# A change to a kernel

A Trainium2 kernel in raw Bass. Each change is traced through the code before it is run; then its result is given, and at the end why.

## The inputs

The reference program's inputs, by name, type and shape:

~~~text
L0_attn_x: float32 [16, 512, 128]
L0_attn_W_in: float32 [128, 512]
L0_attn_W_xp: float32 [256, 129]
L0_attn_W_B: float32 [64, 256]
L0_attn_W_C: float32 [64, 256]
L0_attn_W_out: float32 [256, 128]
L0_attn_D: float32 [256]
L0_attn_A_log: float32 []
L0_ffn_Wg: float32 [8, 128]
L0_ffn_ln_scale: float32 [8, 128]
L0_ffn_ln_bias: float32 [8, 128]
L0_ffn_W1: float32 [8, 128, 32]
L0_ffn_b1: float32 [8, 32]
L0_ffn_W2: float32 [8, 32, 128]
L0_ffn_b2: float32 [8, 128]
L1_attn_Wq: float32 [1024, 128]
L1_attn_Wk: float32 [1024, 128]
L1_attn_Wv: float32 [128, 128]
L1_attn_Wdl: float32 [192, 128]
L1_attn_Wdt: float32 [16, 128]
L1_attn_Wout: float32 [128, 128]
L1_attn_A_log: float32 [16]
L1_attn_dt_bias: float32 [16]
L1_attn_Lp: float32 [16, 12]
L1_attn_ln_g: float32 [128]
L1_attn_ln_b: float32 [128]
L1_ffn_wf: float32 [128, 128]
L1_ffn_uf: float32 [128, 128]
L1_ffn_bf: float32 [128]
L1_ffn_wi: float32 [128, 128]
L1_ffn_ui: float32 [128, 128]
L1_ffn_bi: float32 [128]
L1_ffn_wc: float32 [128, 128]
L1_ffn_uc: float32 [128, 128]
L1_ffn_bc: float32 [128]
L1_ffn_wo: float32 [128, 128]
L1_ffn_uo: float32 [128, 128]
L1_ffn_bo: float32 [128]
L1_ffn_in_c: float32 [128]
~~~

## The kernel

This version passes the check below. Parts that the changes do not touch are left out, as marked.

~~~python
import numpy as np
B, T, D = 16, 512, 128
TILES = T // 128
INNER, STATE = 256, 64
E, HID = 8, 32
H, HS, HD = 16, 64, 8
LEVELS = 10
CHUNK = 32
NODES = 32
EPS = 1e-5
BIG = 1e30
def _weight_columns():
# ... lines 13 to 32 left out
def build(nc, x, weights, consts, out):
# ... lines 34 to 40 left out
    with ExitStack() as ctx:
        def sb(name, cols, dt=fp32, rows=128):
            return ctx.enter_context(nc.sbuf_tensor(name, [rows, cols], dt))
# ... lines 44 to 55 left out
        def k(name, a=0, b=None, rows=128):
            at, width = cat[name]
            return K[0:rows, at + a:at + (width if b is None else b)]
        def tile(t, n, width=128):
            return t[:, n * width:(n + 1) * width]
        ident = k("ident")
# ... lines 62 to 64 left out
        Gh = sb("Gh", H * 128, fp32r)
        Gl = sb("Gl", H * 128, fp32r)
        GT = sb("GT", H * 128)
# ... lines 68 to 71 left out
        neg_a1 = sb("neg_a1", H)
# ... lines 73 to 107 left out
        VDW = 432
        vdw = sb("vdw", TILES * VDW)
        lam = sb("lam", TILES * 160)
        x1Th = sb("x1Th", T, fp32r)
# ... lines 112 to 118 stand in the diff
        nodesT = sb("nodesT", TILES * 512)
        lam_own = sb("lam_own", 64 * 6)
        member = sb("member", NODES)
        left_t = sb("left_t", 128)
# ... lines 123 to 133 left out
        dts = pair[:, 0:10 * 64]
# ... lines 135 to 150 left out
        P1 = [psum(f"p1_{n}") for n in range(5)]
        names = """ident_loaded front_loaded products_loaded consts_loaded heads_loaded loaded folded setup_ps setup_ev bias_ready G_ps G_ready Gh_ready Gl_ready gates_xh_ready gates_xl_ready
            x_loaded st0_ready mv0_ready ln0_steps r0_ready vr_steps q0_ready rr_ready xn_ready xh_ready
            xnT_ps xhT_ps xnT_ready xhT_ready logit_ps top1_steps ohT_ready delta_ps sp0_steps delta_ready decay0_ready
            xi0_ps xi1_ps xi0_ready xi1_ready b0_ps b1_ps bx0_ready bx1_ready h0_ready h1_ready
            c0_ps c1_ps ch0_ready ch1_ready yd0_ready yd1_ready z0_ps z1_ps th0_ready th1_ready
# ... lines 157 to 164 stand in the diff
            cp_ps cp_ready end_loaded0 end_loaded1 end_loaded2 end_sum end_tanh end_add end_pool_add end_stored""".split()
        R = {n: sem(n) for n in names}
        def later(i, n=0):
            return not (isinstance(i, int) and i == 0 and n == 0)
        def view(ap, spec, **sizes):
            return ap.rearrange(spec, **sizes)
        def spread(ap, shape):
            return ap.broadcast_to(shape)
# ... lines 173 to 175 left out
        def schedule(eng, first, stages, last):
            first()
# ... lines 178 to 182 left out
        def _(sp):
            def first():
                load_x(0)
                heads, rest, front = wat["Wq"][0], cat["sel6"][0], wat["Wvdw"][0]
                sp.dma_start(K[:, 0:rest], consts[:, 0:rest]).then_inc(R["ident_loaded"], 16)
                sp.dma_start(W[:, 0:front], weights[:, 0:front]).then_inc(R["front_loaded"], 16)
                sp.dma_start(gx[:, 0:heads - kept], weights[:, kept:heads]).then_inc(R["products_loaded"], 16)
                sp.dma_start(K[:, rest:cwidth], consts[:, rest:cwidth]).then_inc(R["consts_loaded"], 16)
                sp.dma_start(gx[:, heads - kept:wwidth - kept], weights[:, heads:wwidth]).then_inc(R["heads_loaded"], 16)
# ... lines 192 to 221 left out
            def last():
# ... lines 223 to 229 left out
                sp.wait_ge(R["r_ps"], 4 * B)
                load(1, (9, 13), (0, 0))
                sp.wait_ge(R["nodes_ready"], B)
                load(2, (0, 0), (13, 14))
                sp.wait_ge(R["m_ps"], 4 * B)
# ... lines 235 to 242 left out
                for half in range(2):
                    sp.wait_ge(R["end_add"], B - POOL_ADDS + 1 + half)
# ... lines 245 to 248 left out
        def _(pe):
# ... lines 250 to 293 left out
            def first():
# ... lines 295 to 391 left out
            def turn_x1(j):
# ... lines 393 to 397 left out
                for n in range(TILES):
                    mm = pe.transpose(tile(P1[0], n), tile(xn1, n), ident)
# ... lines 400 to 411 left out
            def heads(i, a, b):
                for h in range(a, b):
                    if h < 4:
                        pe.wait_ge(R["vdw_ready"], 4 * i + h + 1)
                    else:
                        pe.wait_ge(R["gx_copied"], 16 * i + h - 2)
                    if h == 0:
                        pe.wait_ge(R["x1Tl_ready"], i + 1)
                    if not later(i) and h % 8 == 0:
                        pe.wait_ge(R["Gl_ready"], h // 8 + 1)
                    pe.matmul(head_bank(h)[:, :], tile(Gl, h), x1Th[:, :], start=True, stop=False)
                    pe.matmul(head_bank(h)[:, :], tile(Gh, h), x1Tl[:, :], start=False, stop=False)
                    pe.matmul(head_bank(h)[:, :], tile(Gh, h), x1Th[:, :], start=False, stop=True).then_inc(R["gx_ps"], 1)
            def running_sums(i):
# ... lines 426 to 428 left out
                for n in range(1, TILES):
                    mm = pe.matmul(P1[2][:, H * n:64], spread(ones[:, 0:1], [128, 128]), g[:, 0:64 - H * n],
                                   start=False, stop=(n == TILES - 1))
# ... lines 432 to 443 stand in the diff
                pe.wait_ge(R["gx_copied"], 16 * i + 15)
                for n in range(TILES):
                    if n == 2:
                        pe.wait_ge(R["gx_copied"], 16 * i + 16)
# ... lines 448 to 451 left out
                    if n % 2 == 1:
                        low_mm.then_inc(R["r_ps"], 1)
                high_mm.then_inc(R["r_ps"], 1)
                pe.wait_ge(R["r_copied"], 4 * i + 1)
# ... lines 456 to 458 left out
                pe.matmul(tile(P1[3], 2), tile(xn1, 1), vp[:, at[1] + 256:at[1] + 384], start=False, stop=True)\
                    .then_inc(R["r_ps"], 1)
            def node_matrices(i):
                pe.wait_ge(R["r_copied"], 4 * i + 4)
                if not later(i):
                    pe.wait_ge(R["G_ready"], 8)
                for g in range(4):
                    if g == 3:
                        pe.wait_ge(R["m_copied"], 4 * i + 1)
# ... lines 468 to 473 left out
                    mm.then_inc(R["m_ps"], 1)
            def pair_scores(i, n):
                if n == 0:
                    if later(i):
                        pe.wait_ge(R["ob_ready"], i)
                    pe.wait_ge(R["gx_copied"], 16 * i + 16)
                else:
                    pe.wait_ge(R["w_ready"], 4 * i + n)
                for c in range(4):
                    mm = pe.matmul(P1[1][32 * c:32 * c + 32, :], x1T[:, 128 * n + 32 * c:128 * n + 32 * c + 32],
                                   view(gx[:, :], "p (h t) -> p h t", h=H)[:, :, 128 * n + 32 * c:128 * n + 32 * c + 32],
                                   start=True, stop=True)
# ... lines 486 to 492 stand in the diff
                pe.matmul(P1[2][:, :], k("left"), tile(nodesT, n, 512), start=True, stop=True).then_inc(R["lam_ps"], 1)
            def levels(i, n):
                pe.wait_ge(R["m_copied"], 4 * i + 4)
# ... lines 496 to 506 left out
            def chunk_values(i, n):
                if n > 0:
                    pe.wait_ge(R["ym_ready"], 4 * i + n)
                pe.wait_ge(R["m_copied"], 4 * i + 4)
                pe.wait_ge(R["w_ready"], 4 * i + n + 1)
                pe.wait_ge(R["vbd_ready"], i + 1)
                for g in range(4):
                    at = 512 * n + 128 * g
                    mm = pe.matmul(tile(P1[3], g), pair[:, at:at + 128], vbd[:, at:at + 128], start=True, stop=True)
# ... lines 516 to 525 left out
            def turn_out(i):
                pe.wait_ge(R["w_ready"], 4 * i + 4)
                pe.wait_ge(R["yt_ready"], 4 * i + 4)
                for n in range(TILES):
                    mm = pe.transpose(tile(P1[1], n), tile(yt, n), ident)
# ... lines 531 to 638 left out
            def last():
# ... lines 640 to 642 left out
                pe.wait_ge(R["gx_copied"], H * i + 1)
# ... lines 644 to 668 left out
        def _(act):
# ... lines 670 to 679 left out
            def fold_heads(order, m):
                act.wait_ge(R["G_ps"], order + 1)
                act.activation(tile((pair, GT)[m % 2], m // 2, 512), P1[(0, 1, 3, 4)[order % 4]][:, :], ACT.Copy,
                               scale=HS ** -0.5).then_inc(R["G_ready"], 1)
            def heads_high_part():
                act.wait_ge(R["G_ready"], 4)
                for half in range(2):
                    act.activation(tile(Gh, half, 1024), tile(pair, half, 1024), ACT.Copy).then_inc(R["Gh_ready"], 1)
            def first():
# ... lines 689 to 691 left out
                act.activation(neg_a0[:, :], w("A0"), ACT.Exp).then_inc(R["setup_ev"], 1)
# ... lines 693 to 721 left out
                act.activation(neg_a1[:, :], w("A1"), ACT.Exp).then_inc(R["setup_ev"], 1)
# ... lines 723 to 730 left out
            def rstd0(j):
# ... lines 732 to 735 left out
                act.activation(sm0[:, 4:8], sm0[:, 0:4], ACT.Exp, scale=-0.5).then_inc(R["r0_ready"], 1)
                act.wait_ge(R["vr_steps"], 2 * j + 2)
                act.activation(sm0[:, 16:20], sm0[:, 12:16], ACT.Ln, bias=EPS).then_inc(R["ln0_steps"], 1)
                act.wait_ge(R["ln0_steps"], 2 * j + 2)
                act.activation(sm0[:, 20:24], sm0[:, 16:20], ACT.Exp, scale=-0.5).then_inc(R["q0_ready"], 1)
# ... lines 741 to 750 left out
            def delta(j):
# ... lines 752 to 754 left out
                act.activation(sp0[:, :], P0[0][:, :], ACT.Abs).then_inc(R["sp0_steps"], 1)
                act.wait_ge(R["sp0_steps"], 3 * j + 1)
                act.activation(sp0[:, :], sp0[:, :], ACT.Exp, scale=-1.0).then_inc(R["sp0_steps"], 1)
                act.wait_ge(R["sp0_steps"], 3 * j + 2)
                act.activation(sp0[:, :], sp0[:, :], ACT.Ln, bias=1.0).then_inc(R["sp0_steps"], 1)
            def decay(j):
                act.wait_ge(R["delta_ready"], j + 1)
                act.activation(decay0[:, :], decay0[:, :], ACT.Exp, scale=neg_a0[:, 0:1]).then_inc(R["decay0_ready"], 1)
# ... lines 763 to 768 left out
            def gate_tanh(j, q):
# ... lines 770 to 772 left out
                act.activation(tile(th, q, T), P0[1 + q][:, :], ACT.Tanh, scale=0.5).then_inc(R[f"th{q}_ready"], 1)
# ... lines 774 to 779 left out
            def rstd(i, mv, sm, ready, ln, done):
# ... lines 781 to 784 left out
                act.activation(sm[:, 4:8], sm[:, 0:4], ACT.Exp, scale=-0.5).then_inc(R[done], 1)
# ... lines 786 to 797 left out
            def values(i):
                if later(i):
                    act.wait_ge(R["vbd_ready"], i)
                if later(i):
                    act.wait_ge(R["vp_ready"], i)
# ... lines 803 to 808 left out
            def heads(i, a, b):
                for h in range(a, b):
                    if h == 0:
                        if later(i):
                            act.wait_ge(R["s_ps"], 4 * i)
                    act.wait_ge(R["gx_ps"], 16 * i + h + 1)
                    act.activation(tile(gx, h, T), head_bank(h)[:, :], ACT.Copy).then_inc(R["gx_copied"], 1)
            def gate_logs(i):
                act.wait_ge(R["dt_in"], i + 1)
                act.activation(dts[:, 64:128], dts[:, 0:64], ACT.Abs).then_inc(R["dt_act"], 1)
                act.wait_ge(R["dt_act"], 3 * i + 1)
                act.activation(dts[:, 128:192], dts[:, 64:128], ACT.Exp, scale=-1.0).then_inc(R["dt_act"], 1)
                act.wait_ge(R["dt_act"], 3 * i + 2)
                act.activation(dts[:, 192:256], dts[:, 128:192], ACT.Ln, bias=1.0).then_inc(R["dt_act"], 1)
            def lam_logs(i):
                if later(i):
                    act.wait_ge(R["nodes_ready"], i)
                if later(i):
                    act.wait_ge(R["alpha_steps"], 2 * i)
                act.wait_ge(R["vdw_ready"], 4 * i + 4)
                act.activation(view(lam[:, :], "p (k c) -> p k c", k=TILES),
                               view(vdw[:, :], "p (k c) -> p k c", k=TILES)[:, :, 128:288], ACT.Abs)\
                    .then_inc(R["lam_steps"], 1)
                act.wait_ge(R["lam_steps"], 3 * i + 1)
                act.activation(lam[:, :], lam[:, :], ACT.Exp, scale=-1.0).then_inc(R["lam_steps"], 1)
                act.wait_ge(R["lam_steps"], 3 * i + 2)
                act.activation(lam[:, :], lam[:, :], ACT.Ln, bias=1.0).then_inc(R["lam_steps"], 1)
            def own_values(i):
# ... lines 837 to 840 left out
                for c in range(4):
                    p = slice(32 * c, 32 * c + 32)
                    cp = act.activation(view(vbd[p, :], "p (n g c v) -> p n g c v", n=TILES, g=4, c=4)[:, :, :, c],
# ... lines 844 to 862 stand in the diff
                    act.wait_ge(R["ob_ready"], i)
                    act.wait_ge(R["c_ready"], B if isinstance(i, int) else i)
                for n in range(a, b):
                    cols = 384 if n == 3 else 512
                    act.wait_ge(R["r_ps"], 4 * i + n + 1)
                    act.activation(rs[:, 512 * n:512 * n + cols], P1[(3, 0, 4, 3)[n]][:, 0:cols], ACT.Copy)\
                        .then_inc(R["r_copied"], 1)
            def node_matrices(i):
                act.wait_ge(R["nodesT_ready"], i + 1)
                for g in range(4):
                    act.wait_ge(R["m_ps"], 4 * i + g + 1)
# ... lines 874 to 877 left out
                    cp.then_inc(R["m_copied"], 1)
# ... lines 879 to 881 left out
            def recurrence(i, n):
                ps, done = (("f_ps", "tf_ready"), ("i_ps", "ti_ready"), ("g_ps", "tg_ready"))[n]
                act.wait_ge(R[ps], i + 1)
                act.activation((tf, ti, tg)[n][:, :], P0[n][:, :], ACT.Tanh, bias=w("gate_b", n, n + 1),
                               scale=(0.5, 0.5, 1.0)[n]).then_inc(R[done], 1)
# ... lines 887 to 891 left out
            def stages(i, j):
# ... lines 893 to 896 left out
                if i is not None:
                    heads(i, 0, 2)
                    gate_logs(i)
                    heads(i, 2, 4)
                if j is not None:
                    turned_n(j)
                if i is not None:
                    heads(i, 4, 5)
                if j is not None:
                    turned_h(j)
                if i is not None:
                    heads(i, 5, 6)
                    lam_logs(i)
                if i is not None:
                    heads(i, 6, 8)
                if j is not None:
# ... lines 913 to 920 stand in the diff
                    heads(i, 12, 14)
                if j is not None:
                    decay(j)
                if i is not None:
# ... lines 925 to 933 stand in the diff
                gelus()
                if j is not None:
                    gate_tanh(j, 0)
# ... lines 937 to 953 left out
            def last():
# ... lines 955 to 959 left out
                heads(i, 0, 4)
                exps()
                recurrence(i, 0)
                recurrence(i, 1)
# ... lines 964 to 975 stand in the diff
                for b in range(B):
                    end_tanh(b)
                project_out(i)
                logs()
                rstd2(i)
            schedule(act, first, stages, last)
        @block.vector
        def _(dve):
            steps = [0]
            def step(ins):
                steps[0] += 1
# ... lines 987 to 994 stand in the diff
                w1 = view(w("W1"), "p (e h) -> p e h", e=E)
                step(dve.tensor_tensor(w1, w1, spread(w("lns").unsqueeze(2), [128, E, HID]), ALU.mult))
                step(dve.tensor_scalar(w("Wout0"), w("Wout0"), 0.5, None, ALU.mult))
            def expert_sums():
                b2 = w("b2", rows=32)
                part, rest = th[0:32, 0:128], th[0:32, 128:256]
                step(dve.memset(th[0:32, 256:384], 0.0))
                for n in range(3):
                    step(dve.tensor_copy(b2_b[:, :], b2 if n == 0 else rest))
                    step(dve.tensor_copy(part, b2_b[:, :]))
                    if n < 2:
                        step(dve.tensor_tensor(rest, b2 if n == 0 else rest, part, ALU.subtract))
                    step(dve.scalar_tensor_tensor(th[0:32, 256:384], part, k("b2_part", n, n + 1, 32), th[0:32, 256:384],
                                                  ALU.mult, ALU.add))
                step(dve.tensor_copy(b2_b[:, :], th[0:32, 256:384]))
            def later_weights():
                step(dve.tensor_tensor_scan(upto[:, :], spread(ones[:, 0:1], [128, 128]), ident, 0.0, ALU.mult, ALU.add))
                dve.wait_ge(R["loaded"], 16)
                dl = w("Wvdw", 128, 288)
                step(dve.tensor_tensor(dl, dl, w("Lp"), ALU.mult))
                step(dve.tensor_scalar(w("gates_c"), w("gates_c"), 0.5, None, ALU.mult))
                step(dve.tensor_scalar(w("gate_b", 0, 2), w("gate_b", 0, 2), 0.5, None, ALU.mult))
                step(dve.tensor_scalar(cell[:, :], spread(w("c0"), [128, T]), 2.0, None, ALU.mult))
            def node_vectors():
                step(dve.transpose(left_t[:, :], k("left")))
                step(dve.tensor_reduce(member[:, :], view(left_t[:, :], "p (c n) -> p n c", c=4), AX.X, ALU.add))
                step(dve.tensor_tensor(member[:, :], member[:, :], k("right"), ALU.add))
                at = 0
                for level in range(5, 0, -1):
                    count = CHUNK >> level
                    last = dve.tensor_reduce(rbit[:, level - 1:level], k("right", at, at + count), AX.X, ALU.add)
                    at += count
                step(last)
                step(dve.memset(ones_to[:, 0:1], 1.0))
                for level in range(1, 6):
                    step(dve.tensor_tensor(ones_to[:, level:level + 1], ones_to[:, level - 1:level],
                                           rbit[:, level - 1:level], ALU.mult))
                step(dve.scalar_tensor_tensor(own_coef[:, 0:5], ones_to[:, 1:6], -2.0, ones_to[:, 0:5], ALU.mult, ALU.add))
                step(dve.tensor_copy(own_coef[:, 5:6], ones_to[:, 5:6]))
                left = view(k("left"), "p (c s) -> p c s", c=4)
                step(dve.scalar_tensor_tensor(left, spread(k("own_chunk").unsqueeze(2), [128, 4, CHUNK]), k("diag", 31, 32),
                                              left, ALU.mult, ALU.add))
            def gates_low_part():
                dve.wait_ge(R["setup_ev"], 7)
                step(dve.tensor_scalar(neg_a1[:, :], neg_a1[:, :], -1.0, None, ALU.mult))
                dve.wait_ge(R["gates_xh_ready"], 1)
                dve.tensor_tensor(gates_xl[:, :], w("gates_x"), gates_xh[:, :], ALU.subtract).then_inc(R["gates_xl_ready"], 1)
            def heads_low_part(half):
                dve.wait_ge(R["Gh_ready"], half + 1)
                dve.tensor_tensor(tile(Gl, half, 1024), tile(pair, half, 1024), tile(Gh, half, 1024), ALU.subtract)\
                    .then_inc(R["Gl_ready"], 1)
            def first():
# ... lines 1047 to 1104 left out
            def top1(j):
# ... lines 1106 to 1112 left out
                dve.tensor_tensor(eq, lg, spread(mx.unsqueeze(2), [32, 16, E]), ALU.is_ge).then_inc(R["top1_steps"], 1)
# ... lines 1114 to 1156 left out
            def gate0(j, q):
# ... lines 1158 to 1161 left out
                dve.scalar_tensor_tensor(tile(y, q, T), tile(xi, q, T), w("Dskip", q, q + 1), tile(y, q, T),
                                         ALU.mult, ALU.add).then_inc(R[f"yd{q}_ready"], 1)
# ... lines 1164 to 1167 left out
            def sum0(j):
# ... lines 1169 to 1171 left out
                dve.tensor_tensor(x1[:, :], P0[2][:, :], xin[:, :], ALU.add).then_inc(R["x1_ready"], 1)
            def norm1(i):
# ... lines 1174 to 1176 left out
                if later(i):
                    dve.wait_ge(R["skip_ready"], i)
                    dve.wait_ge(R["r_ps"], 4 * i)
                normalise(xn1, x1, mv1, sm1[:, 4:8]).then_inc(R["xn1_ready"], 1)
            def low_part(i):
                dve.wait_ge(R["x1Th_ready"], i + 1)
                dve.tensor_tensor(x1Tl[:, :], x1T[:, :], x1Th[:, :], ALU.subtract).then_inc(R["x1Tl_ready"], 1)
            def gate_inputs(i):
                c = lambda n: dts[:, 64 * n:64 * n + 64]
                heads = lambda ap: view(ap, "p (k h) -> p k h", k=TILES)
# ... lines 1187 to 1189 left out
                dve.tensor_tensor(heads(c(0)), view(vdw[:, :], "p (k c) -> p k c", k=TILES)[:, :, 288:304],
                                  spread(w("dtb").unsqueeze(1), [128, TILES, H]), ALU.add).then_inc(R["dt_in"], 1)
            def gates1(i):
                c = lambda n: dts[:, 64 * n:64 * n + 64]
                heads = lambda ap: view(ap, "p (k h) -> p k h", k=TILES)
                dve.wait_ge(R["dt_act"], 3 * i + 2)
                dve.tensor_scalar(c(4), c(2), 1.0, 1.0, ALU.add, ALU.subtract).then_inc(R["dt_steps"], 1)
                dve.wait_ge(R["dt_act"], 3 * i + 3)
                dve.wait_ge(R["dt_steps"], 6 * i + 1)
                dve.scalar_tensor_tensor(c(5), c(4), 0.0, c(4), ALU.is_equal, ALU.add).then_inc(R["dt_steps"], 1)
# ... lines 1200 to 1207 left out
                dve.scalar_tensor_tensor(c(8), c(0), 0.0, c(7), ALU.max, ALU.add).then_inc(R["dt_steps"], 1)
                dve.wait_ge(R["dt_steps"], 6 * i + 6)
                dve.tensor_tensor(heads(c(9)), heads(c(8)), spread(neg_a1[:, :].unsqueeze(1), [128, TILES, H]), ALU.mult)\
                    .then_inc(R["g_ready"], 1)
            def lam_sum(i):
                dve.wait_ge(R["lam_steps"], 3 * i + 3)
                l = view(lam[:, :], "p (k c) -> p k c", k=TILES)
                dve.scalar_tensor_tensor(l, view(vdw[:, :], "p (k c) -> p k c", k=TILES)[:, :, 128:288], 0.0, l,
                                         ALU.max, ALU.add).then_inc(R["lam_ready"], 1)
            def fold_own(i):
                dve.wait_ge(R["lam_ready"], i + 1)
                if later(i):
                    dve.wait_ge(R["nodes_ready"], i)
                l = view(lam[:, :], "p (m l) -> p m l", l=LEVELS)
                own = view(lam_own[:, :], "p (m l) -> p m l", l=6)
                dve.tensor_tensor(own, spread(l[:, :, 0:1], [128, 64, 6]),
                                  spread(own_coef[:, :].unsqueeze(1), [128, 64, 6]), ALU.mult).then_inc(R["own_steps"], 1)
                dve.tensor_tensor(l[:, :, 1:6], l[:, :, 1:6],
                                  spread(rbit[:, :].unsqueeze(1), [128, 64, 5]), ALU.mult).then_inc(R["own_steps"], 1)
                dve.wait_ge(R["own_steps"], 2 * i + 2)
                dve.tensor_tensor(l[:, :, 1:6], l[:, :, 1:6], own[:, :, 0:5], ALU.add).then_inc(R["lamx_ready"], 1)
            def node_lams(i):
                dve.wait_ge(R["lamx_ready"], i + 1)
# ... lines 1231 to 1236 left out
                for level in range(5, 0, -1):
                    count = CHUNK >> level
                    dve.tensor_tensor(nd[:, :, at:at + count], spread(l[:, :, level:level + 1], [128, 64, count]),
                                      spread(member[:, at:at + count].unsqueeze(1), [128, 64, count]), ALU.mult)
                    at += count
                dve.tensor_copy(nd[:, :, at:at + 1], own[:, :, 5:6]).then_inc(R["nodes_ready"], 1)
            def node_rows(i):
                dve.wait_ge(R["nodes_ready"], i + 1)
                if later(i):
                    dve.wait_ge(R["lam_ps"], 4 * i)
                dve.transpose(nodesT[:, :], nodes[:, :]).then_inc(R["nodesT_ready"], 1)
            def token_sums(i):
                dve.wait_ge(R["cgT_ps"], i + 1)
# ... lines 1250 to 1269 stand in the diff
                    last = dve.tensor_tensor(view(alpha[:, :], "p (l k h) -> p l k h", l=4, k=TILES)[:, :, n],
                                             view(lam[:, :], "p (k h l) -> p k l h", k=TILES, l=LEVELS)[:, n, 6:10],
                                             spread(view(k("alpha_mask"), "p (l k) -> p l k", l=4)[:, :, n:n + 1], [128, 4, H]),
                                             ALU.mult)
# ... lines 1274 to 1282 stand in the diff
                    dve.wait_ge(R["y1_ps"], 4 * i)
                dve.transpose(view(pair[:, :], "p (m t) -> p m t", t=CHUNK), spread(cgt[:, :].unsqueeze(2), [128, 64, CHUNK]))\
                    .then_inc(R["cgrow_ready"], 1)
# ... lines 1286 to 1292 stand in the diff
                dve.tensor_tensor(tile(pair, n, 512), tile(pair, n, 512), P1[1][:, :], ALU.mult)\
                    .then_inc(R["w_ready"], 1)
            def level_sum(i, n):
                dve.wait_ge(R["lev_ps"], 4 * i + n + 1)
                al = view(alpha[:, :], "p (l k h) -> p k l h", l=4, k=TILES)[:, n]
                runs = [[(0, 0, 2)], [(0, 0, 3)], [(0, 0, 2), (2, 3, 1)], [(0, 0, 4)]][n]
                for at, level, count in runs:
                    o = view(lv[:, 128 * at:128 * (at + count)], "p (l h e) -> p l h e", l=count, e=HD)
                    p = view(P1[0][:, 128 * at:128 * (at + count)], "p (l h e) -> p l h e", l=count, e=HD)
                    last = dve.tensor_tensor(o, p, spread(al[:, level:level + count].unsqueeze(3), [128, count, H, HD]),
# ... lines 1303 to 1306 left out
                dve.tensor_reduce(lvs[:, :], view(lv[:, 0:128 * count], "p (l v) -> p v l", l=count), AX.X, ALU.add)\
                    .then_inc(R["levsum_ready"], 1)
            def own_heads(i, n):
# ... lines 1310 to 1312 left out
                dve.tensor_tensor(view(tile(ym, n % 2, 512), "p (m a e) -> p m a e", m=16, a=4),
                                  view(P1[3][:, :], "p (m a e) -> p m a e", m=16, a=4),
                                  spread(k("own_head").unsqueeze(1).unsqueeze(3), [128, 16, 4, HD]), ALU.mult)\
                    .then_inc(R["ym_ready"], 1)
            def tile_sum(i, n):
# ... lines 1318 to 1322 left out
                dve.tensor_tensor(tile(yt, n), lvs[:, :], P1[4][:, 0:128], ALU.add).then_inc(R["yt_ready"], 1)
            def attention_out(i):
                dve.wait_ge(R["wo_ps"], i + 1)
                dve.wait_ge(R["skip_ready"], i + 1)
                dve.tensor_tensor(ob[:, :], P1[1][:, :], skip[:, :], ALU.add).then_inc(R["ob_ready"], 1)
# ... lines 1328 to 1333 left out
            def recurrence(i):
# ... lines 1335 to 1337 left out
                dve.scalar_tensor_tensor(tf[:, :], tf[:, :], 1.0, cell[:, :], ALU.add, ALU.mult)
                dve.wait_ge(R["tg_ready"], i + 1)
                dve.wait_ge(R["ti_ready"], i + 1)
                dve.scalar_tensor_tensor(ti[:, :], ti[:, :], 1.0, tg[:, :], ALU.add, ALU.mult).then_inc(R["ig_ready"], 1)
                dve.wait_ge(R["ig_ready"], i + 1)
                dve.wait_ge(R["g_ps"], i + 1)
                dve.scalar_tensor_tensor(cell[:, :], tf[:, :], 0.5, ti[:, :], ALU.mult, ALU.add).then_inc(R["c_ready"], 1)
            def cell_out():
                dve.wait_ge(R["cp_ps"], 1)
                dve.tensor_tensor(view(c_out[:, :], "p (k d) -> p k d", d=D), view(P0[0][:, :], "p (k d) -> p k d", d=D),
                                  spread(w("bo").unsqueeze(1), [128, TILES, D]), ALU.add).then_inc(R["cp_ready"], 1)
            def end_add(b):
# ... lines 1350 to 1356 left out
                dve.tensor_tensor(end_hx[b], P0[b % 3][:, :], end_res[b], ALU.add).then_inc(R["end_add"], 1)
            def stages(i, j):
# ... lines 1359 to 1367 left out
                        attention_out(i - 1)
                    token_sums(i)
                    token_rows(i)
# ... lines 1371 to 1377 stand in the diff
                    delta(j)
                if i is not None:
                    level_weights(i)
# ... lines 1381 to 1424 left out
            def last_attention_out():
                dve.wait_ge(R["wo_ps"], B)
                dve.wait_ge(R["res_ready"], B - 1)
                dve.tensor_tensor(ob[:, :], P1[1][:, :], xn1[:, :], ALU.add).then_inc(R["ob_ready"], 1)
            def last_norm():
                dve.wait_ge(R["mv2_ready"], B)
                for n in range(TILES):
                    last = dve.scalar_tensor_tensor(tile(skip, n), tile(ob, n), mv2[:, 2 * n:2 * n + 1], w("lng"),
                                                    ALU.subtract, ALU.mult)
# ... lines 1434 to 1437 left out
                for n in range(TILES):
                    done = dve.scalar_tensor_tensor(tile(end_hx[B - 1], n), tile(skip, n), sm2[:, 4 + n:5 + n],
                                                    tile(end_hx[B - 1], n), ALU.mult, ALU.add)
                    if n % 2 == 1:
                        done.then_inc(R["end_add"], 1)
            def last():
                i = B - 1
                attention_out(i - 1)
                gate_inputs(i)
                stats2(i - 1)
                gates1(i)
# ... lines 1449 to 1455 stand in the diff
                level_weights(i)
                node_lams(i)
                cell_out()
# ... lines 1459 to 1485 left out
            schedule(dve, first, stages, last)
        @block.gpsimd
        def _(pool):
            def residual(j):
# ... lines 1490 to 1492 left out
                pool.tensor_tensor(view(res[:, :], "p (k d) -> p k d", d=D), view(x1[:, :], "p (k d) -> p k d", d=D),
                                   spread(w("lnbias").unsqueeze(1), [128, TILES, D]), ALU.add).then_inc(R["res_init"], 1)
            def pair_differences(i):
                pool.wait_ge(R["loaded"], 16)
                pool.wait_ge(R["cgrow_ready"], i + 1)
                for n in range(TILES):
                    pw = view(tile(pair, n, 512), "p (m t) -> p m t", t=CHUNK)
                    pool.tensor_tensor(pw, pw, spread(cgt[:, H * n:H * n + H].unsqueeze(2), [128, H, CHUNK]), ALU.subtract)\
                        .then_inc(R["diff_ready"], 1)
# ... lines 1502 to 1512 stand in the diff
                                                  spread(e[:, level:level + count].unsqueeze(3), [128, count, H, HD]),
                                                  ALU.mult)
                        at += 128 * count
                last.then_inc(R["vp_ready"], 1)
# ... lines 1517 to 1521 left out
            def finish(i):
                pool.wait_ge(R["n_ready"], i + 1)
                pool.tensor_tensor(view(skip[:, :], "p (k d) -> p k d", d=D), view(skip[:, :], "p (k d) -> p k d", d=D),
                                   spread(w("lng").unsqueeze(1), [128, TILES, D]), ALU.mult).then_inc(R["ng_ready"], 1)
                pool.wait_ge(R["ng_ready"], i + 1)
                pool.tensor_tensor(res[:, :], res[:, :], skip[:, :], ALU.add).then_inc(R["res_ready"], 1)
            def last_residual():
                pool.wait_ge(R["x1_ready"], B)
                pool.wait_ge(R["xn1_ready"], B)
                pool.tensor_tensor(view(x1[:, :], "p (k d) -> p k d", d=D), view(x1[:, :], "p (k d) -> p k d", d=D),
                                   spread(w("lnbias").unsqueeze(1), [128, TILES, D]), ALU.add).then_inc(R["res_init"], 1)
            def end_sum(b):
                rows = lambda ap: view(ap, "p (k d) -> p k d", d=D)
                hx = view(vdw[:, :], "p (k c) -> p k c", k=TILES)[:, :, 304:432] if b == B - 1 else rows(end_hx[b])
                pool.tensor_tensor(rows(end_hx[b]), hx, rows(c_out[:, :]), ALU.add).then_inc(R["end_sum"], 1)
            def end_add(b):
                pool.wait_ge(R["end_tanh"], b + 1)
                pool.tensor_tensor(end_hx[b], end_hx[b], end_res[b], ALU.add).then_inc(R["end_pool_add"], 1)
            def last():
# ... lines 1541 to 1545 left out
                pool.wait_ge(R["nodes_ready"], B)
# ... lines 1547 to 1573 left out
def _consts():
    p = np.arange(128)
    q, c = p % CHUNK, p // CHUNK
    ident = np.eye(128, dtype=np.float32)
# ... lines 1578 to 1581 left out
    for level in range(5, 0, -1):
        size = 1 << level
        for m in range(CHUNK // size):
            inside = (q // size == m)
            first = q % size < size // 2
# ... lines 1587 to 1590 left out
    alpha = np.zeros((128, 4, TILES), np.float32)
# ... lines 1592 to 1617 left out
def kernel(**inputs):
# ... lines 1619 to 1624 left out
    heads = lambda v: _np.concatenate([_columns_of(v[:H * HS // 2], HS), _columns_of(v[H * HS // 2:], HS)], 0)
# ... lines 1626 to 1658 left out
~~~

## The check

Each version is built for the chip and then run in the instruction-level simulator with its race detector on. The run must end, and the outputs must be finite and agree with the reference within bounds. A version can fail by a data race, a semaphore race, a deadlock, NaN or inf, wrong values, a read of memory that it has not written, or a refusal by the build. The simulator fills memory that was never written with NaN and refuses most reads of bytes that still belong to an earlier tile. The race detector takes semaphore waits and drains, with what follows from them, as order. Queue order serves between TensorE's matmuls and transposes, except in the row-tile case below; on another engine it does not order a compute instruction's write after an earlier compute instruction's read, whatever the distance. It also counts as data races, when nothing orders them, two engines on one PSUM bank and 32-partition quadrant, reads included; two matmuls from different row tiles of one tiling mode into one bank and quadrant; and two Pool instructions in which different Q7 cores both read or both write the same 16 partitions, the cores being counted from each operand's start partition. A wait on an engine's compute instruction covers its earlier compute instructions. Most reads of SBUF or PSUM bytes last written under another tensor's name are refused, padding included.

## Change 1, to the kernel above

~~~diff
--- before.py
+++ after.py
@@ -112,7 +112,9 @@
         x1Tl = sb("x1Tl", T, fp32r)
         cgt = sb("cgt", 64)
         lev = sb("lev", 256)
-        e4 = sb("e4", 256)
+        e4 = sb("e4", 320)
+        neg_ident = sb("neg_ident", 128)
+        hide = sb("hide", 1)
         alpha = sb("alpha", 256)
         gx = sb("gx", H * T)
         pair = sb("pair", TILES * 512)
@@ -157,8 +159,8 @@
             sz0_ready sz1_ready y0_ready y1_ready u0_ps u1_ps g0_ready g1_ready out0_ps x1_ready
             st1_ready mv1_ready ln1_ready r1_ready xn1_ready x1T_ps x1T_ready x1Th_ready x1Tl_ready vdw_ps vdw_ready hx_stored
             lam_steps lam_ready dt_in dt_act dt_steps g_ready cgT_ps cgt_ready cgc_ps
-            lev_diff lev_neg e4_ready alpha_steps beta_ready vp_ready r_ps r_copied m_ps m_copied
-            gx_ps gx_copied cgrow_ready diff_ready diff_abs decay_ready own_steps lamx_ready nodes_ready nodesT_ready
+            lev_abs e4_ready alpha_steps vp_ready r_ps r_copied m_ps m_copied
+            gx_ps gx_copied cgrow_ready diff_ready decay_ready own_steps lamx_ready nodes_ready nodesT_ready
             s_ps lam_ps dlam_ready w_ready vbd_zero vbd_ready y1_ps ym_ready y2_ps lev_ps lev_ready levsum_ready
             yt_ready ytT_ps ytT_ready wo_ps ob_ready st2_ready mv2_ready ln2_ready r2_ready n_ready
             res_init skip_ready ng_ready res_ready res_stored f_ps i_ps g_ps tf_ready ti_ready tg_ready ig_ready c_ready
@@ -432,12 +434,14 @@
                 mm.then_inc(R["cgT_ps"], 1)
             def left_ends(i):
                 pe.wait_ge(R["cgt_ready"], i + 1)
-                pe.matmul(P1[2][:, 64:128], k("sel6"), cgt[:, :], start=True, stop=True)
-                pe.matmul(P1[2][:, 128:192], k("sel7"), cgt[:, :], start=True, stop=True)
-                pe.matmul(P1[2][:, 192:224], k("sel_last"),
-                          view(cgt[:, :], "p (a b h) -> p a b h", a=2, b=2)[:, :, 0, :], start=True, stop=True)
-                pe.matmul(P1[2][:, 224:240], k("sel_last"), cgt[:, 16:32], start=True, stop=True)\
-                    .then_inc(R["cgc_ps"], 1)
+                c = cgt[:, :]
+                pe.matmul(P1[2][:, 64:128], k("sel6"), c, start=True, stop=True)
+                pe.matmul(P1[2][:, 128:192], k("sel7"), c, start=True, stop=True)
+                first = spread(view(c, "p (a b h) -> p a b h", a=2, b=2)[:, :, 0:1, :], [128, 2, 2, H])
+                pe.matmul(P1[2][:, 192:320], neg_ident[:, :], spread(c.unsqueeze(1), [128, 2, 64]), start=True, stop=False)
+                pe.matmul(P1[2][:, 192:256], k("sel_last"), first, start=False, stop=False)
+                pe.matmul(P1[2][:, 256:320], k("sel_last"), spread(c[:, H:2 * H].unsqueeze(1), [128, TILES, H]),
+                          start=False, stop=True).then_inc(R["cgc_ps"], 1)
             def left_halves(i):
                 pe.wait_ge(R["vp_ready"], i + 1)
                 low, high, at = slice(0, 64), slice(64, 128), (0, 512, 896, 1280)
@@ -486,7 +490,7 @@
                 mm.then_inc(R["s_ps"], 1)
             def pair_levels(i, n):
                 if n == 0:
-                    pe.wait_ge(R["lev_diff"], i + 1)
+                    pe.wait_ge(R["lev_abs"], i + 1)
                     pe.wait_ge(R["nodesT_ready"], i + 1)
                 else:
                     pe.wait_ge(R["dlam_ready"], 4 * i + n)
@@ -844,19 +848,20 @@
                                         view(view(vdw[p, :], "p (n c) -> p n c", n=TILES)[:, :, 0:128],
                                              "p n (g v) -> p n g v", g=4), ACT.Copy)
                 cp.then_inc(R["vbd_ready"], 1)
+            def level_distance(i):
+                act.wait_ge(R["cgc_ps"], i + 1)
+                act.activation(lev[:, :], P1[2][:, 64:320], ACT.Abs).then_inc(R["lev_abs"], 1)
             def level_decay(i):
-                act.wait_ge(R["lev_neg"], i + 1)
+                act.wait_ge(R["lev_abs"], i + 1)
                 if later(i):
                     act.wait_ge(R["vp_ready"], i)
-                act.activation(e4[:, :], lev[:, :], ACT.Exp).then_inc(R["e4_ready"], 1)
-            def pair_distance(i):
-                for n in range(TILES):
+                act.activation(e4[:, 0:64], lev[:, 0:64], ACT.Exp, scale=-1.0)
+                act.activation(e4[:, 64:128], lev[:, 0:64], ACT.Exp, bias=hide[:, 0:1], scale=-1.0)
+                act.activation(e4[:, 128:320], lev[:, 64:256], ACT.Exp, scale=-1.0).then_inc(R["e4_ready"], 1)
+            def pair_decay(i, a, b):
+                for n in range(a, b):
                     act.wait_ge(R["diff_ready"], 4 * i + n + 1)
-                    act.activation(tile(pair, n, 512), tile(pair, n, 512), ACT.Abs).then_inc(R["diff_abs"], 1)
-            def pair_decay(i):
-                for n in range(TILES):
-                    act.wait_ge(R["diff_abs"], 4 * i + n + 1)
-                    act.activation(tile(pair, n, 512), tile(pair, n, 512), ACT.Exp, scale=-1.0).then_inc(R["decay_ready"], 1)
+                    act.activation(tile(pair, n, 512), tile(pair, n, 512), ACT.Exp).then_inc(R["decay_ready"], 1)
             def left_halves(i, a, b):
                 if a == 0 and later(i):
                     act.wait_ge(R["m_ps"], 4 * i)
@@ -913,8 +918,10 @@
                     delta(j)
                 if i is not None:
                     heads(i, 8, 10)
+                    level_distance(i)
+                    heads(i, 10, 11)
                     level_decay(i)
-                    heads(i, 10, 12)
+                    heads(i, 11, 12)
                 if j is not None:
                     xi_copy(j)
                 if i is not None:
@@ -925,9 +932,9 @@
                     heads(i, 14, H)
                     if later(i):
                         rstd2(i - 1)
-                    pair_distance(i)
+                    pair_decay(i, 0, 2)
                     left_halves(i, 0, 2)
-                    pair_decay(i)
+                    pair_decay(i, 2, TILES)
                     left_halves(i, 2, TILES)
                     own_values(i)
                     node_matrices(i)
@@ -964,12 +971,13 @@
                 heads(i, 4, 6)
                 recurrence(i, 2)
                 heads(i, 6, 8)
+                level_distance(i)
                 level_decay(i)
                 heads(i, 8, 11)
                 heads(i, 11, H)
-                pair_distance(i)
+                pair_decay(i, 0, 2)
                 left_halves(i, 0, 2)
-                pair_decay(i)
+                pair_decay(i, 2, TILES)
                 left_halves(i, 2, TILES)
                 own_values(i)
                 node_matrices(i)
@@ -987,8 +995,10 @@
                 ins.then_inc(R["folded"], 1)
                 dve.wait_ge(R["folded"], steps[0])
             def expert_weights():
-                half = k("beta_mask", 0, 1)
-                step(dve.tensor_tensor(half, half, k("beta_mask", 1, 2), ALU.add))
+                step(dve.tensor_scalar(hide[:, :], k("alpha_mask", 0, 1), -1e4, None, ALU.mult))
+                step(dve.tensor_scalar(neg_ident[:, :], ident, -1.0, None, ALU.mult))
+                for end in (k("sel6"), k("sel7")):
+                    step(dve.tensor_tensor(end, end, ident, ALU.subtract))
                 step(dve.tensor_copy(expert_b[:, :], k("expert", rows=32)))
                 dve.wait_ge(R["setup_ps"], 2)
                 dve.tensor_tensor(bias_u[:, :], P1[0][:, 0:2], w("b1"), ALU.add).then_inc(R["bias_ready"], 1)
@@ -1250,20 +1260,6 @@
                 if later(i):
                     dve.wait_ge(R["diff_ready"], 4 * i)
                 dve.tensor_copy(cgt[:, :], P1[2][:, 0:64]).then_inc(R["cgt_ready"], 1)
-            def level_factors(i):
-                dve.wait_ge(R["cgc_ps"], i + 1)
-                P = P1[2]
-                dve.tensor_tensor(view(lev[:, 0:128], "p (a m) -> p a m", a=2), view(P[:, 64:192], "p (a m) -> p a m", a=2),
-                                  spread(cgt[:, :].unsqueeze(1), [128, 2, 64]), ALU.subtract)
-                dve.tensor_tensor(view(lev[:, 128:192], "p (a b h) -> p a b h", a=2, b=2),
-                                  spread(view(P[:, 192:224], "p (a h) -> p a h", a=2).unsqueeze(2), [128, 2, 2, H]),
-                                  view(cgt[:, :], "p (a b h) -> p a b h", a=2, b=2), ALU.subtract)
-                dve.tensor_tensor(view(lev[:, 192:256], "p (a h) -> p a h", a=TILES),
-                                  spread(P[:, 224:240].unsqueeze(1), [128, TILES, H]),
-                                  view(cgt[:, :], "p (a h) -> p a h", a=TILES), ALU.subtract).then_inc(R["lev_diff"], 1)
-                dve.wait_ge(R["lev_diff"], i + 1)
-                dve.scalar_tensor_tensor(lev[:, :], lev[:, :], -1.0, lev[:, :], ALU.mult, ALU.min)\
-                    .then_inc(R["lev_neg"], 1)
             def level_weights(i):
                 dve.wait_ge(R["lam_ready"], i + 1)
                 for n in range(TILES):
@@ -1274,9 +1270,8 @@
                 last.then_inc(R["alpha_steps"], 1)
                 dve.wait_ge(R["e4_ready"], i + 1)
                 dve.wait_ge(R["alpha_steps"], 2 * i + 1)
-                dve.tensor_tensor(alpha[:, :], alpha[:, :], e4[:, :], ALU.mult).then_inc(R["alpha_steps"], 1)
-                dve.wait_ge(R["alpha_steps"], 2 * i + 2)
-                dve.tensor_scalar(e4[:, 0:64], e4[:, 0:64], k("beta_mask", 0, 1), None, ALU.mult).then_inc(R["beta_ready"], 1)
+                dve.tensor_tensor(alpha[:, 0:64], alpha[:, 0:64], e4[:, 0:64], ALU.mult)
+                dve.tensor_tensor(alpha[:, 64:256], alpha[:, 64:256], e4[:, 128:320], ALU.mult).then_inc(R["alpha_steps"], 1)
             def token_rows(i):
                 dve.wait_ge(R["cgt_ready"], i + 1)
                 if later(i):
@@ -1286,7 +1281,7 @@
             def pair_weights(i, n):
                 dve.wait_ge(R["decay_ready"], 4 * i + n + 1)
                 dve.wait_ge(R["lam_ps"], 4 * i + n + 1)
-                dve.tensor_tensor(tile(pair, n, 512), tile(pair, n, 512), P1[2][:, :], ALU.mult)\
+                dve.scalar_tensor_tensor(tile(pair, n, 512), tile(pair, n, 512), 1.0, P1[2][:, :], ALU.min, ALU.mult)\
                     .then_inc(R["dlam_ready"], 1)
                 dve.wait_ge(R["s_ps"], 4 * i + n + 1)
                 dve.wait_ge(R["dlam_ready"], 4 * i + n + 1)
@@ -1371,7 +1366,6 @@
                 if j is not None:
                     turn_logits(j)
                 if i is not None:
-                    level_factors(i)
                     lam_sum(i)
                     fold_own(i)
                 if j is not None:
@@ -1449,7 +1443,6 @@
                 norm2(i - 1)
                 token_sums(i)
                 token_rows(i)
-                level_factors(i)
                 lam_sum(i)
                 fold_own(i)
                 recurrence(i)
@@ -1502,11 +1495,11 @@
             def level_values(i):
                 if later(i):
                     pool.wait_ge(R["r_ps"], 4 * i)
-                pool.wait_ge(R["beta_ready"], i + 1)
+                pool.wait_ge(R["e4_ready"], i + 1)
                 at = 0
                 for n, runs in enumerate((((0, 4),), ((0, 2), (3, 1)), ((0, 3),), ((0, 2),))):
                     v = view(vdw[:, VDW * n:VDW * n + 128], "p (h e) -> p h e", e=HD)
-                    e = view(e4[:, :], "p (l k h) -> p k l h", l=4, k=TILES)[:, n]
+                    e = view(e4[:, 64:320], "p (l k h) -> p k l h", l=4, k=TILES)[:, n]
                     for level, count in runs:
                         last = pool.tensor_tensor(view(vp[:, at:at + 128 * count], "p (s h e) -> p s h e", s=count, e=HD),
                                                   spread(v.unsqueeze(1), [128, count, H, HD]),
~~~

### Trace

1. Diff in order.
- `e4` grows from 256 to 320 columns; `neg_ident` (128) and `hide` (1) are new.
- `lev_diff`, `lev_neg`, `beta_ready` and `diff_abs` go; `lev_abs` comes.
- PE `left_ends` fills P1[2] columns 64:320 with finished differences.
- PE `pair_levels` waits on `lev_abs`.
- ACT gains `level_distance`; `level_decay` becomes three Exps; `pair_distance` goes; `pair_decay` takes a range and drops Abs.
- DVE setup writes `hide`, `neg_ident`, `sel6`, `sel7`.
- DVE `level_factors` goes; the alpha product splits in two; the beta product goes; `pair_weights` clips at 1.
- Pool `level_values` waits on `e4_ready` and reads `e4[:, 64:320]`.

2. Space: 64+128+1 columns add 772 bytes per partition before padding. The full allocation is left out, so no total can be formed.

3. Values from `left_ends`. After setup `sel6` and `sel7` hold selection minus identity, so 64:128 and 128:192 get c_end − c; a token that is its own end gets 1−1=0. Columns 192:320 first get −c twice. `first` takes k=0 and k=2, each repeated over b, which matches the old (a b h) layout. `c[:, H:2 * H]` is the old 16:32, repeated four times. Element counts: 2·2·16=64 into 192:256, 4·16=64 into 256:320, 2·64=128 into 192:320. All agree.

4. Do the flags keep the sums? Each start=True clears the bank's bits but not its data, as the Trainium skill's PSUM page says. Columns 0:64 are finished and already copied to `cgt`, since PE waits `cgt_ready`. The start at 192:320 is the last one; it sets the bits of 192:320, and the next two matmuls without start add there. No other start falls between them. The accumulation holds.

5. Bank P1[2] between engines. DVE copies 0:64, then `cgt_ready`, PE, `cgc_ps`, ACT Abs, `lev_abs`, and PE `pair_levels(i, 0)` overwrites. For i=0 the wait is 1, for i=15 it is 16. DVE touches the bank again only after `lam_ps`. `head_bank` is left out; the bank already had to hold live data across this stretch, and the end of that stretch is now guarded by `lev_abs` in place of `lev_diff`.

6. Is `lev` overwritten under an earlier ACT read? `level_distance(i)` has no direct wait on `e4_ready` i. DVE `level_weights(i-1)` waits `e4_ready` ≥ i, later DVE issues the copy with `cgt_ready` i+1, PE waits it and raises `cgc_ps` i+1, and ACT waits that. The chain covers the three Exps of i−1. The Abs result is awaited by `lev_abs` before the Exps. Closed.

7. `e4` write after read. Pool's reads are covered by `vp_ready` ≥ i. DVE's two alpha products of i−1 precede its `cgt_ready` i+1 copy, so the same chain covers them. The increment sits on the third Exp; a wait on it covers the earlier two.

8. Level layout. `e4[:, 0:64]` is unmasked level 6, 64:128 is masked level 6, and 128:320 is levels 7 to 9. Alpha takes 0:64 and 128:320, 64+192=256. Pool takes 64:320 as (l k h), l=0 masked. `hide` is −1e4 where `alpha_mask` column 0 is 1; exp(−1e4−|x|) is 0, and with bias 0 it is the plain factor. That matches a left/right complement if the mask is the level-6 right half. The mask's filling is left out, but `al` indexes l=0 as this level.

9. `alpha_steps`: mask 2i+1, product 2i+2, still two per trip, so `lam_logs` at 2i agrees. The DVE wait for 2i+2 is gone; is `level_sum` exposed? In the last trip `level_weights` precedes `node_lams`; `nodesT_ready` follows from `nodes_ready`, ACT `node_matrices` waits it, `m_copied` 4i+4 releases PE `levels`, and `lev_ps` releases `level_sum`. That orders the product first. In `stages` the calls after `level_weights` are left out.

10. Removed DVE waits on `cgc_ps` and `lev_diff`. The next `cgt` write waits `cgT_ps` i+1, a later PE instruction than `left_ends(i-1)`, so PE's reads are covered; `diff_ready` 4i covers Pool's, and through `cgrow_ready` the DVE transpose. `lam_sum` follows directly now, with `lam_steps` 3i+3 behind `lam_logs`, which waited `nodes_ready` i and `alpha_steps` 2i. `fold_own` then waits `lam_ready`, which covers all earlier DVE work.

11. Pool loses the DVE `beta_ready`. Does `vdw` stay ordered? ACT's `lam_logs` waits `vdw_ready` 4i+4 before `level_decay` in `stages`, so `e4_ready` carries it. In `last` the place of `lam_logs` lies in left-out lines. `vp` overwriting is still guarded by `r_ps` 4i.

12. Pair decay without Abs. The 32-block transpose gives pair[s,(m,t)] = c_t, and Pool subtracts c_s. For t ≥ s this is a sum of negative gates, so Exp is at most 1 and equals the old value. For t < s Exp exceeds 1 and `min` cuts it to 1. Is the factor there exactly 0? Own coefficients at a level are nonzero only when all lower bits of t are one; t in the left half is then its last token, so every s in that half is ≤ t. `rbit` zeroes the level term for t in the left half. So for s > t the sum is of zeros, and 1·0=0.

13. Could Exp overflow? A large gate sum over 31 tokens could give +inf, and min(inf, 1)=1 before the product, so no inf·0. Gate sizes are left out. The `scalar_tensor_tensor` has one PSUM tensor input, which VectorE permits.

14. Counts: `pair_decay(0,2)` and `(2,4)` wait `diff_ready` 4i+1..4i+4 and give four `decay_ready`. Pool's differences do not wait on `r_copied`, so no cycle forms. `level_distance` stands where, or before, `level_decay` already waited transitively on `cgc_ps`.

15. Setup writers: `sel6` onward arrives with `consts_loaded`, a separate DMA from `ident_loaded`. `expert_weights` has no such wait in its own lines; `node_vectors` has none either and reads `left`. The order in DVE `first` is left out, as is whether `beta_mask` lay past `sel6`. A missing wait there would be a race with the load. PE and ACT readers are ordered behind `step` and `cgt_ready`.

16. Forecast: no printed line shows a fault. The riskiest new access is the in-place update of `sel6` during setup, whose load wait is left out. Among printed accesses it is the Abs into `lev`, closed by the `e4_ready`, `cgt_ready`, `cgc_ps` chain. A race on the load is the likeliest failure; a pass is more likely.

Verdict before the run: it passes the check (chance of passing: 71 in 100).

### Result

The version produced NaN or inf.

~~~text
NonfiniteError: dt.float32@pair_set:[[2048, 128], [1, 512]]_acted has 25066 nonfinite elements, 38.2476806640625%
~~~

## Trying a fix

The message names one 512-column tile of `pair` after an activation: 25066 of its 128·512 = 65536 elements, 38.2 per cent, are nonfinite. It does not say which tile. `token_rows` puts c_t there and `pair_differences` subtracts c_s. As c falls along a chunk, t < s gives a positive difference; such places number 16·4·496 = 31744 per tile, enough to hold the 25066. The new `pair_decay` drops Abs and scale -1.0, so its Exp overflows there. Step 13 allowed for this inf but relied on the later `ALU.min` in `pair_weights`; the check refuses it already at Exp's output. The exponent must be capped first. Taking min(c_t, c_s) in `token_rows` makes the difference min(c_t - c_s, 0) and keeps ScalarE's single pass. The level Exps already follow Abs.

~~~diff
--- before.py
+++ after.py
@@ -161,5 +161,5 @@
             lam_steps lam_ready dt_in dt_act dt_steps g_ready cgT_ps cgt_ready cgc_ps
             lev_abs e4_ready alpha_steps vp_ready r_ps r_copied m_ps m_copied
-            gx_ps gx_copied cgrow_ready diff_ready decay_ready own_steps lamx_ready nodes_ready nodesT_ready
+            gx_ps gx_copied cgrow_steps cgrow_ready diff_ready decay_ready own_steps lamx_ready nodes_ready nodesT_ready
             s_ps lam_ps dlam_ready w_ready vbd_zero vbd_ready y1_ps ym_ready y2_ps lev_ps lev_ready levsum_ready
             yt_ready ytT_ps ytT_ready wo_ps ob_ready st2_ready mv2_ready ln2_ready r2_ready n_ready
@@ -1277,6 +1277,9 @@
                 if later(i):
                     dve.wait_ge(R["y1_ps"], 4 * i)
-                dve.transpose(view(pair[:, :], "p (m t) -> p m t", t=CHUNK), spread(cgt[:, :].unsqueeze(2), [128, 64, CHUNK]))\
-                    .then_inc(R["cgrow_ready"], 1)
+                rows = view(pair[:, :], "p (m t) -> p m t", t=CHUNK)
+                own = spread(cgt[:, :].unsqueeze(2), [128, 64, CHUNK])
+                dve.transpose(rows, own).then_inc(R["cgrow_steps"], 1)
+                dve.wait_ge(R["cgrow_steps"], i + 1)
+                dve.tensor_tensor(rows, rows, own, ALU.min).then_inc(R["cgrow_ready"], 1)
             def pair_weights(i, n):
                 dve.wait_ge(R["decay_ready"], 4 * i + n + 1)
~~~

Exp now receives at most 0, so every result lies between 0 and 1, and places with t < s become 1 before their zero factor. `cgrow_steps` orders the minimum after the transpose, and `cgrow_ready` still rises once per trip, after both. No column is added; one semaphore comes where the change removed more than it added. The remaining risk is a second fault hidden by the early stop, such as the setup load order; a pass is likelier. Chance of passing: 80 in 100.

The patched version passed the check.

The run confirms that a cap before the Exp removes the nonfinite tile and that no second fault stopped the check; the patched version was not run on a chip. For the check it cures the fault. It adds one VectorE pass over the 2048 columns of `pair`, with a VectorE wait on `cgrow_steps` before it. The `ALU.min` with 1.0 in `pair_weights` is now redundant; no run tested dropping it.

## Why change 1 failed

The deciding rule is the check's: inf in an activation's result fails, even where the next instruction would clip it. Before the change, `ACT.Abs` and `scale=-1.0` kept the exponent at or below 0. On a chip, which has no such check, the clip would probably turn inf into 1, times a level factor of 0: harmless, not run. The Trainium skill's ScalarE page says that exp overflows far positive.

On a chip. Only the checker objects to this; by the code and the pages no harm to the result on a chip follows (not run).

The trace in hindsight. Step 13 reached the place and closed it wrongly: "min(inf, 1)=1 before the product, so no inf·0". It followed the value to the consumer and assumed that only a final NaN or inf counts. The check lists "NaN or inf" as a failure apart from the demand that the outputs be finite, and `pair` is no output.

The added `ALU.min` itself showed that Exp was expected to exceed 1, and no printed line bounds the difference once Abs is gone. A float32 Exp overflows above about 88.7; over 31 tokens a mean gate size near 2.9 is enough. Overflow needed to be treated as the leading risk, even with the inputs unprinted.

Step 12 got the algebra right, with Exp above 1 for t < s, but stopped at the clipped value. Step 16 then ranked a load race first and said that no printed line shows a fault. The patched version keeps the setup that step 15 doubted and passes, so no fault appeared there.

To carry over. When a change drops an Abs or a sign before an Exp and clips afterwards, bound the Exp's input over the masked elements too. Under this check an inf in the intermediate tile fails even if the next instruction would clip it.
